# A change to a kernel

A Trainium2 kernel in Tile for eight cores. Each change is traced through the code before it is run; then its result is given, and at the end why.

## The inputs

From the reference program:

~~~python
kernel_name = 'mk_early_fusion_d1_tok_img1024_r4_9262cf'
~~~

The reference program's inputs, by name, type and shape, before any split over the cores:

~~~text
x: bfloat16 [32, 3, 96, 96]
txt: bfloat16 [32, 77, 256]
L0_tok_ln1_g: bfloat16 [768]
L0_tok_ln1_b: bfloat16 [768]
L0_tok_W_proj: bfloat16 [768, 256]
L0_tok_b_proj: bfloat16 [256]
L0_tok_ln2_g: bfloat16 [256]
L0_tok_ln2_b: bfloat16 [256]
L0_tok_cls_token: bfloat16 [1, 1, 256]
L0_tok_pos_emb: bfloat16 [1, 37, 256]
L0_attn_ln_gamma: bfloat16 [256]
L0_attn_ln_beta: bfloat16 [256]
L0_attn_w_qkv: bfloat16 [256, 3072]
L0_attn_w_out: bfloat16 [1024, 256]
L0_ffn_gate_w: bfloat16 [16, 256]
L0_ffn_gate_b: bfloat16 [16]
L0_ffn_We1: bfloat16 [16, 256, 128]
L0_ffn_be1: bfloat16 [16, 128]
L0_ffn_We2: bfloat16 [16, 128, 256]
L0_ffn_be2: bfloat16 [16, 256]
L0_ffn_We3: bfloat16 [16, 256, 128]
L0_ffn_be3: bfloat16 [16, 128]
L0_ffn_ws1: bfloat16 [256, 256]
L0_ffn_bs1: bfloat16 [256]
L0_ffn_ws2: bfloat16 [256, 256]
L0_ffn_bs2: bfloat16 [256]
L0_ffn_ws3: bfloat16 [256, 256]
L0_ffn_bs3: bfloat16 [256]
~~~

## The kernel

This version passes the check below. Lines that stand in the diff are not repeated here, as marked.

~~~python
import numpy as np
import ml_dtypes
import concourse.bass as bass
from concourse import mybir
F32 = mybir.dt.float32
BF = mybir.dt.bfloat16
ACT = mybir.ActivationFunctionType
OP = mybir.AluOpType
AX = mybir.AxisListType
NI = 4
NT = 114
D = 256
NH = 16
NE = 16
TOK = NI * NT
# ... lines 16 to 72 stand in the diff
        we1 = wp.tile([128, NE, 2, 128], BF, name="we1")
        we3 = wp.tile([128, NE, 2, 128], BF, name="we3")
        we2 = wp.tile([128, NE, D], BF, name="we2")
        ws1 = wp.tile([128, 2, D], BF, name="ws1")
        ws3 = wp.tile([128, 2, D], BF, name="ws3")
        ws2 = wp.tile([128, 2, D], BF, name="ws2")
# ... lines 79 to 117 stand in the diff
            r0 += n
# ... lines 119 to 139 stand in the diff
            SY.dma_start(out=t_[:], in_=I[k].rearrange("(t p) n -> p t n", p=128))
        for q4 in range(2):
            e0, e1 = q4 * 8, q4 * 8 + 8
            SY.dma_start(out=we1[:, e0:e1], in_=I["ffn_We1"][e0:e1].rearrange("e (t p) i -> p e t i", p=128))
            SY.dma_start(out=we3[:, e0:e1], in_=I["ffn_We3"][e0:e1].rearrange("e (t p) i -> p e t i", p=128))
# ... lines 145 to 247 stand in the diff
        G.memset(mneg[:], 0.0)
# ... lines 249 to 280 stand in the diff
                for t in range(2):
# ... lines 282 to 308 stand in the diff
            mT = wk.tile([128, TOK], BF, name="mT")
            V.tensor_copy(mT[:], pm[:].rearrange("p i t -> p (i t)"))
            scT = bank("S", [128, 4, 512], bufs=1)
            for hh in range(4):
# ... lines 313 to 322 stand in the diff
                             vb[:, im, g * 4 + hh, :], start=True, stop=True)
                rc = st.tile([NT, 4], F32, name="rc")
                V.reciprocal(rc[:], po[0:NT, :, 64])
                V.tensor_tensor(Ot[:, im, g * 4:g * 4 + 4, :], po[0:NT, :, 0:64],
                                rc[:].unsqueeze(2).to_broadcast([NT, 4, 64]), OP.mult)
                pT = bank("aux", [128, 2, NT], BF)
                for t in range(2):
                    T.transpose(pT[:, t, :],
# ... lines 331 to 336 stand in the diff
        G.memset(xlT[:, :, :, NT:], 0.0)
        lg = ap_.tile([NT, NI, 16], F32, name="lg")
        for im in range(NI):
            pa = bank("mm", [128, 256])
            for kt in range(8):
                T.matmul(pa[:], OT[:, kt, im, :], wo[:, kt, :], start=(kt == 0), stop=(kt == 7))
            V.tensor_tensor(h[:, im, :], h[:, im, :], pa[0:NT], OP.add)
            bs = st.tile([128, 6], F32, name="bs")
# ... lines 345 to 351 stand in the diff
            V.tensor_copy(xh[:, 0], xf[:])
            G.tensor_tensor(xh[:, 1], xf[:], xh[:, 0], OP.subtract)
            for w_, dst in ((0, xfT), (1, xlT)):
                pt = bank("aux", [128, 2, NT], BF)
                for t in range(2):
                    T.transpose(pt[:, t, :], xh[:, w_, t * 128:(t + 1) * 128], ident[0:NT, 0:NT])
                S.copy(dst[:, :, im, 0:NT], pt[:])
            pl = bank("aux", [128, 16])
            n = 0
            for src in (xfT, xlT):
                for t in range(2):
                    T.matmul(pl[:], src[:, t, im, :], gwT[:, t, :], start=(n == 0), stop=(n == 3))
                    n += 1
            V.tensor_copy(lg[:, im, :], pl[0:NT])
        def bc16(t_):
            return t_[:].unsqueeze(2).to_broadcast([NT, NI, 16])
        mx = st.tile([NT, NI], F32, name="mx")
        V.tensor_reduce(mx[:], lg[:], AX.X, OP.max)
        V.tensor_tensor(lg[:], lg[:], bc16(mx), OP.subtract)
        ex = ap_.tile([NT, NI, 16], F32, name="ex")
        S.activation(ex[:], lg[:], ACT.Exp)
        sm = st.tile([NT, NI], F32, name="sm")
        V.tensor_reduce(sm[:], ex[:], AX.X, OP.add)
        V.reciprocal(sm[:], sm[:])
        V.tensor_tensor(ex[:], ex[:], bc16(sm), OP.mult)
        sb = ap_.tile([NT, NI, 16], F32, name="sb")
        V.tensor_tensor(sb[:], ex[:], gb[:].unsqueeze(1).to_broadcast([NT, NI, 16]), OP.add)
        s2 = sb[:].rearrange("p i (q two) -> p (i q) two", two=2)
        psum_ = ap_.tile([NT, NI * 8], F32, name="psum_")
        pmax_ = ap_.tile([NT, NI * 8], F32, name="pmax_")
        V.tensor_tensor(psum_[:], s2[:, :, 0], s2[:, :, 1], OP.add)
        V.tensor_tensor(pmax_[:], s2[:, :, 0], s2[:, :, 1], OP.max)
        a2 = psum_[:].rearrange("p (q two) -> p q two", two=2)
        b2 = pmax_[:].rearrange("p (q two) -> p q two", two=2)
        gs = ap_.tile([NT, NI * 4], F32, name="gs")
        gt = ap_.tile([NT, NI * 4], F32, name="gt")
        V.tensor_tensor(gs[:], a2[:, :, 0], a2[:, :, 1], OP.max)
        V.tensor_tensor(gt[:], b2[:, :, 0], b2[:, :, 1], OP.add)
        V.tensor_tensor(gs[:], gs[:], gt[:], OP.max)
        g2 = gs[:].rearrange("p (q two) -> p q two", two=2)
        hi = ap_.tile([NT, NI * 2], F32, name="hi")
        lo = ap_.tile([NT, NI * 2], F32, name="lo")
        V.tensor_tensor(hi[:], g2[:, :, 0], g2[:, :, 1], OP.max)
        V.tensor_tensor(lo[:], g2[:, :, 0], g2[:, :, 1], OP.min)
        hi2 = hi[:].rearrange("p (i two) -> p i two", two=2)
        lo2 = lo[:].rearrange("p (i two) -> p i two", two=2)
        th = ap_.tile([NT, NI], F32, name="th")
        tl = ap_.tile([NT, NI], F32, name="tl")
        V.tensor_tensor(th[:], hi2[:, :, 0], hi2[:, :, 1], OP.min)
        V.tensor_tensor(tl[:], lo2[:, :, 0], lo2[:, :, 1], OP.max)
        V.tensor_tensor(th[:], th[:], tl[:], OP.max)
        drop = ap_.tile([NT, NI, 4], F32, name="drop")
        V.tensor_tensor(drop[:], gs[:].rearrange("p (i q) -> p i q", q=4),
                        th[:].unsqueeze(2).to_broadcast([NT, NI, 4]), OP.is_lt)
        V.tensor_scalar(drop[:], drop[:], -1e30, None, OP.mult)
        V.tensor_tensor(sb[:].rearrange("p i (q f) -> p (i q) f", f=4),
                        sb[:].rearrange("p i (q f) -> p (i q) f", f=4),
                        drop[:].rearrange("p i q -> p (i q)").unsqueeze(2).to_broadcast([NT, NI * 4, 4]), OP.add)
        cw = ap_.tile([NT, NI, 17], BF, name="cw")
        V.memset(cw[:], 1.0)
        cT = ap_.tile([17, PADC], BF, name="cT")
        G.memset(cT[:, TOK:], 0.0)
        pc4 = bank("aux", [17, NI, NT], BF)
        for im in range(NI):
            t8 = st.tile([NT, 8], F32, name="t8")
            V.max(t8[:], sb[:, im, :])
            V.scalar_tensor_tensor(cw[:, im, 0:16], sb[:, im, :], t8[:, 1:2], ex[:, im, :], OP.is_ge, OP.mult)
            T.transpose(pc4[:, im, :], cw[:, im, :], ident[0:NT, 0:NT])
        V.tensor_copy(cT[:, 0:TOK], pc4[:].rearrange("p i t -> p (i t)"))
        cd = nc.dram_tensor("cd", [16, TOK], BF)
        SY.dma_start(out=cd[:, :], in_=cT[0:16, 0:TOK])
        cB = ap_.tile([128, NE, TOK], BF, name="cB")
        for q4 in range(4):
            SY.dma_start(out=cB[:, q4 * 4:q4 * 4 + 4, :],
# ... lines 426 to 474 stand in the diff
~~~

## The check

Each version is built for the chip and then run in the instruction-level simulator with its race detector on. The run must end, and the outputs must be finite and agree with the reference within bounds. A version can fail by a data race, a semaphore race, a deadlock, NaN or inf, wrong values, a read of memory that it has not written, or a refusal by the build. The simulator fills memory that was never written with NaN and refuses most reads of bytes that still belong to an earlier tile. Tile gives a tile its slot at its first write; tiles of one tag take their slots in the order in which the code first writes them, while other ready work may be reordered; a deadlock over slots is found when the kernel is built. The race detector takes semaphore waits and drains, with what follows from them, as order. Queue order serves between TensorE's matmuls and transposes, except in the row-tile case below; on another engine it does not order a compute instruction's write after an earlier compute instruction's read, whatever the distance. It also counts as data races, when nothing orders them, two engines on one PSUM bank and 32-partition quadrant, reads included; two matmuls from different row tiles of one tiling mode into one bank and quadrant; and two Pool instructions in which different Q7 cores both read or both write the same 16 partitions, the cores being counted from each operand's start partition. A wait on an engine's compute instruction covers its earlier compute instructions. Most reads of SBUF or PSUM bytes last written under another tensor's name are refused, padding included.

## Change 1, to the kernel above

~~~diff
--- before.py
+++ after.py
@@ -16,57 +16,45 @@
 PADC = 472
 EPS = 1e-5
 SHARD = ("core_a", "core_b", "hbm")
-EVEN = list(range(1, 37)) + [0] + list(range(37, 114))
-ODD = list(range(37, 101)) + list(range(1, 37)) + [0] + list(range(101, 114))
-ORDER = [EVEN, ODD]
-P0 = [0, 64]
+ORDER = list(range(1, 37)) + [0] + list(range(37, 114))
+NP = 36
 def input_shard_spec():
     return {"x": (SHARD, None, None, None), "txt": (SHARD, None, None)}
-def _rope_tables():
+def _consts():
     inv = 1.0 / 10000.0 ** (np.arange(0, 64, 2, dtype=np.float64) / 64)
-    cos = np.zeros((128, TOK), np.float32)
-    sin = np.zeros((128, 2, TOK), np.float32)
-    for img in range(NI):
-        ref = np.array(ORDER[img % 2])
-        p = np.maximum(ref - 1, 0).astype(np.float64)
-        ang = inv[:, None] * p[None, :]
-        for h in range(4):
-            cos[32 * h:32 * h + 32, img * NT:(img + 1) * NT] = np.cos(ang)
-            sin[32 * h:32 * h + 32, 0, img * NT:(img + 1) * NT] = -np.sin(ang)
-            sin[32 * h:32 * h + 32, 1, img * NT:(img + 1) * NT] = np.sin(ang)
-    return np.concatenate([cos, sin.reshape(128, 2 * TOK)], axis=1).astype(ml_dtypes.bfloat16)
-def _consts():
-    ident = np.eye(128, dtype=np.float32)
-    sel = np.zeros((128, 128), np.float32)
+    p = np.maximum(np.array(ORDER) - 1, 0).astype(np.float64)
+    ang = np.tile(inv[:, None] * p[None, :], (4, 1))
+    ident = np.eye(128)
+    sel = np.zeros((128, 128))
     sel[::32, :] = 1.0
-    return np.concatenate([ident, sel], axis=1).astype(ml_dtypes.bfloat16)
+    sel2 = np.zeros((128, 128))
+    sel2[100, :] = 1.0
+    parts = [ident, sel, sel2, np.cos(ang), -np.sin(ang), np.sin(ang)]
+    return np.concatenate(parts, axis=1).astype(np.float32).astype(ml_dtypes.bfloat16)
 def kernel(tc, ins, outs):
     nc = tc.nc
     out = outs[0]
     T, V, S, G, SY = nc.tensor, nc.vector, nc.scalar, nc.gpsimd, nc.sync
     I = {k.replace("L0_", ""): v[:] for k, v in ins.items()}
-    rope_d = nc.inline_tensor(_rope_tables(), name="ropetab")
     cst_d = nc.inline_tensor(_consts(), name="csttab")
     with tc.tile_pool(name="w", bufs=1) as wp, \
             tc.tile_pool(name="a", bufs=1) as ap_, \
             tc.tile_pool(name="wk", bufs=2) as wk, \
             tc.tile_pool(name="st", bufs=4) as st, \
             tc.psum_pool(name="ps", bufs=1) as ps:
-        XW = 16 + 72 * 96 + 464
-        x_sb = wp.tile([128, XW], BF, name="x_sb")
-        xsq = wp.tile([128, 460, 2], BF, name="xsq")
-        wpj = wp.tile([128, 6, 256], BF, name="wpj")
-        gW = wp.tile([128, 6, 258], BF, name="gW")
-        g1c = wp.tile([128, 6], BF, name="g1c")
-        g1f = wp.tile([128, 6], F32, name="g1f")
-        b1c = wp.tile([128, 6], BF, name="b1c")
-        b1b = wp.tile([128, 6, 128], BF, name="b1b")
+        x_sb = wp.tile([128, 1152 + 448], BF, name="x_sb")
+        xsq = wp.tile([128, 16 * 72 + 32], BF, name="xsq")
+        wpj = wp.tile([48, 16, 256], BF, name="wpj")
+        gW = wp.tile([128, 16, 258], BF, name="gW")
+        g1c = wp.tile([48, 2, 16], BF, name="g1c")
+        g1f = wp.tile([48, 16], F32, name="g1f")
         ones = wp.tile([128, 128], BF, name="ones")
         hb = wp.tile([NT, NI, D], BF, name="hb")
-        posz = wp.tile([NT, 2, D], BF, name="posz")
-        bc = wp.tile([128, 3, D], BF, name="bc")
-        cst = wp.tile([128, 256], BF, name="cst")
-        rope = wp.tile([128, 3 * TOK], BF, name="rope")
+        posz = wp.tile([NT, D], BF, name="posz")
+        posp = wp.tile([NP, D], BF, name="posp")
+        vec = wp.tile([1, 3, D], BF, name="vec")
+        gbr = wp.tile([1, 16], BF, name="gbr")
+        cst = wp.tile([128, 384 + 3 * NT], BF, name="cst")
         wq = wp.tile([128, 2, 3072], BF, name="wq")
         wr = wp.tile([128, 2, 4, 2, 2, 128], BF, name="wr")
         wo = wp.tile([128, 8, D], BF, name="wo")
@@ -79,39 +67,37 @@
         be2 = wp.tile([17, D], BF, name="be2")
         rows = wp.tile([40, 128], BF, name="rows")
         gw = wp.tile([16, D], BF, name="gw")
-        gb = wp.tile([NT, 16], BF, name="gb")
         ident = cst[:, 0:128]
         osel = cst[:, 128:256]
-        V.memset(x_sb[:, 6912:XW], 0.0)
-        V.memset(hb[0:36, 0::2, :], 0.0)
-        V.memset(hb[64:100, 1::2, :], 0.0)
-        V.memset(posz[:], 0.0)
+        sel2 = cst[:, 256:384]
+        xs = I["x"]
+        wsrc = I["tok_W_proj"].rearrange("(p j c) e -> c p j e", j=16, c=3)
+        V.memset(hb[0:36, :, :], 0.0)
+        G.memset(posz[:], 0.0)
         V.memset(ones[:], 1.0)
         V.memset(gW[:, :, 256:258], 1.0)
-        xs = I["x"]
+        V.memset(x_sb[:, 1152:1600], 1.0)
+        SY.dma_start(out=hb[37:114, :, :], in_=I["txt"].rearrange("b t d -> t b d"))
+        S.dma_start(out=cst[:], in_=cst_d[:])
+        cls = I["tok_cls_token"].rearrange("a b d -> (a b) d")
+        G.dma_start(out=hb[36:37, :, :], in_=cls.unsqueeze(1).to_broadcast([1, NI, D]))
+        G.dma_start(out=posz[36:37, :], in_=I["tok_pos_emb"][0, 0:1])
         with nc.allow_non_contiguous_dma(reason="patch layout"):
-            for sh in range(8):
-                eng = (SY, S, G)[sh % 3]
-                eng.dma_start(
-                    out=x_sb[sh::8, 16 - 2 * sh:16 - 2 * sh + 6912].rearrange("p (n w) -> p n w", w=96),
-                    in_=xs.rearrange("b c (h p) w -> p (b c h) w", p=16))
-            SY.dma_start(out=wpj[:], in_=I["tok_W_proj"].rearrange("(p r) e -> p r e", r=6))
-            G.dma_start(out=g1c[:], in_=I["tok_ln1_g"].rearrange("(p r) -> p r", r=6))
-            G.dma_start(out=b1c[:], in_=I["tok_ln1_b"].rearrange("(p r) -> p r", r=6))
-            txt = I["txt"]
-            te = txt.rearrange("(b two) t d -> two t b d", two=2)
-            SY.dma_start(out=hb[37:114, 0::2, :], in_=te[0])
-            S.dma_start(out=hb[0:64, 1::2, :], in_=te[1, 0:64])
-            S.dma_start(out=hb[101:114, 1::2, :], in_=te[1, 64:77])
-            cls = I["tok_cls_token"].rearrange("a b d -> (a b) d")
-            for par, sl in ((0, 36), (1, 100)):
-                for im in (0, 1):
-                    G.dma_start(out=hb[sl:sl + 1, par + 2 * im, :], in_=cls)
-                G.dma_start(out=posz[sl:sl + 1, par, :], in_=I["tok_pos_emb"][0, 0:1])
-                G.dma_start(out=posz[P0[par]:P0[par] + 36, par, :], in_=I["tok_pos_emb"][0, 1:37])
-            for i, k in enumerate(("tok_b_proj", "tok_ln2_g", "tok_ln2_b")):
-                G.dma_start(out=bc[:, i, :], in_=I[k].unsqueeze(0).to_broadcast([128, D]))
-        S.dma_start(out=cst[:], in_=cst_d[:])
+            for c in range(3):
+                SY.dma_start(out=wpj[c * 16:c * 16 + 16], in_=wsrc[c])
+            for c in range(3):
+                G.dma_start(out=g1c[c * 16:c * 16 + 16, 0, :],
+                            in_=I["tok_ln1_g"].rearrange("(p j c) -> c p j", j=16, c=3)[c])
+            for pr in range(2):
+                for b in range(2):
+                    for c in range(3):
+                        p = pr * 64 + c * 16
+                        (S if pr else SY).dma_start(
+                            out=x_sb[p:p + 16, b * 576:(b + 1) * 576].rearrange("p (h w) -> p h w", w=96),
+                            in_=xs[2 * pr + b, c].rearrange("(h p) w -> p h w", p=16))
+            for c in range(3):
+                G.dma_start(out=g1c[c * 16:c * 16 + 16, 1, :],
+                            in_=I["tok_ln1_b"].rearrange("(p j c) -> c p j", j=16, c=3)[c])
         r0 = 0
         for k, n in (("attn_ln_gamma", 2), ("attn_ln_beta", 2), ("ffn_bs1", 2), ("ffn_bs3", 2)):
             G.dma_start(out=rows[r0:r0 + n], in_=I[k].rearrange("(a b) -> a b", a=n))
@@ -119,21 +105,18 @@
         for k in ("ffn_be1", "ffn_be3"):
             G.dma_start(out=rows[r0:r0 + 16], in_=I[k])
             r0 += 16
+        for i, k in enumerate(("tok_b_proj", "tok_ln2_g", "tok_ln2_b")):
+            G.dma_start(out=vec[:, i, :], in_=I[k].unsqueeze(0))
+        G.dma_start(out=posp[:], in_=I["tok_pos_emb"][0, 1:37])
         qsrc = I["attn_w_qkv"].rearrange("(t p) n -> p t n", p=128)
-        for g in range(4):
+        for g in range(2):
             for o in (0, 1024):
-                SY.dma_start(out=wq[:, :, o + g * 256:o + (g + 1) * 256],
-                             in_=qsrc[:, :, o + g * 256:o + (g + 1) * 256])
-                for t in range(2):
-                    G.tensor_copy(wr[:, o // 1024, g, t].rearrange("p a (h d) -> p a h d", h=4),
-                                  wq[:, t, o + g * 256:o + (g + 1) * 256].rearrange(
-                                      "p (h a d) -> p a h d", h=4, a=2))
-            if g == 0:
-                SY.dma_start(out=rope[:], in_=rope_d[:])
-                SY.dma_start(out=wq[:, :, 2048:3072], in_=qsrc[:, :, 2048:3072])
+                SY.dma_start(out=wq[:, :, o + g * 512:o + (g + 1) * 512],
+                             in_=qsrc[:, :, o + g * 512:o + (g + 1) * 512])
+        SY.dma_start(out=wq[:, :, 2048:3072], in_=qsrc[:, :, 2048:3072])
         SY.dma_start(out=wo[:], in_=I["attn_w_out"].rearrange("(t p) n -> p t n", p=128))
         G.dma_start(out=gw[:], in_=I["ffn_gate_w"])
-        G.dma_start(out=gb[:], in_=I["ffn_gate_b"].unsqueeze(0).to_broadcast([NT, 16]))
+        G.dma_start(out=gbr[:], in_=I["ffn_gate_b"].unsqueeze(0))
         G.dma_start(out=be2[0:16], in_=I["ffn_be2"])
         G.dma_start(out=be2[16:17], in_=I["ffn_bs2"].unsqueeze(0))
         for t_, k in ((ws1, "ffn_ws1"), (ws3, "ffn_ws3"), (ws2, "ffn_ws2")):
@@ -145,103 +128,126 @@
             SY.dma_start(out=we2[:, e0:e1], in_=I["ffn_We2"][e0:e1].rearrange("e p d -> p e d"))
         def bank(tag, shape, dt=F32, bufs=2):
             return ps.tile(shape, dt, name=tag, tag=tag, bufs=bufs)
-        def rstd_of(var, scale, eps, rows_, nm):
-            ebias = epsb[0:rows_, eps]
+        mhalf = wp.tile([128, 1], F32, name="mhalf")
+        V.memset(mhalf[:], -0.5)
+        def rstd_of(var, scale, eps, n, nm):
             r = st.tile([128, 1], F32, name="rs_" + nm, tag="rs_" + nm)
-            S.activation(r[0:rows_], var, ACT.Ln, bias=ebias, scale=scale)
-            S.activation(r[0:rows_], r[0:rows_], ACT.Exp, scale=-0.5)
+            V.tensor_scalar(r[0:n], var, scale, eps, OP.mult, OP.add)
+            G.tensor_tensor(r[0:n], r[0:n], mhalf[0:n], OP.pow)
             return r
-        epst = wp.tile([128, 2], F32, name="epst")
-        V.memset(epst[:, 0:1], EPS)
-        V.memset(epst[:, 1:2], EPS * EPS)
-        class _E:
-            def __getitem__(self, k):
-                return epst[k[0], k[1]:k[1] + 1]
-        epsb = _E()
+        def stats(src, n, scale, eps, nm):
+            bs = st.tile([128, 6], F32, name="bs_" + nm)
+            V.bn_stats(bs[0:n], src)
+            mv = st.tile([128, 2], F32, name="mv_" + nm)
+            V.bn_aggr(mv[0:n], bs[0:n])
+            return mv, rstd_of(mv[0:n, 1:2], scale, eps, n, nm)
+        h = ap_.tile([NT, NI, D], F32, name="h")
+        for im in range(NI):
+            G.tensor_tensor(h[:, im, :], hb[:, im, :], posz[:], OP.add)
         pc = bank("aux", [128, 40], BF)
         T.transpose(pc[:], rows[:], ident[0:40, 0:40])
         cols = wp.tile([128, 40], F32, name="cols")
         V.tensor_copy(cols[:], pc[:])
-        pg = bank("aux", [128, 2, 16], BF)
-        for t in range(2):
-            T.transpose(pg[:, t, :], gw[:, t * 128:(t + 1) * 128], ident[0:16, 0:16])
-        gwT = wp.tile([128, 2, 16], BF, name="gwT")
-        V.tensor_copy(gwT[:], pg[:])
-        h = ap_.tile([NT, NI, D], F32, name="h")
-        for par in range(2):
-            p0 = P0[par]
-            G.tensor_tensor(posz[p0:p0 + 36, par, :], posz[p0:p0 + 36, par, :], bc[p0:p0 + 36, 2, :], OP.add)
+        xT = ap_.tile([128, 2, NI, 128], BF, name="xT")
+        G.memset(xT[:, :, :, NT:], 0.0)
+        def attn_in(im, n, lo):
+            mv, r = stats(h[0:n, im, :], n, 1.0 + EPS, EPS * EPS, "a")
+            xn = wk.tile([NT, D], BF, name="xn")
+            V.tensor_scalar(xn[0:n], h[0:n, im, :], mv[0:n, 0:1], r[0:n], OP.subtract, OP.mult)
+            pt = bank("aux", [128, 2, 128], BF)
+            for t in range(2):
+                T.transpose(pt[:, t, 0:n], xn[0:n, t * 128:(t + 1) * 128], ident[0:n, 0:n])
+            for t in range(2):
+                S.activation(xT[:, t, im, lo:n], pt[:, t, lo:n], ACT.Identity,
+                             bias=cols[:, 2 + t:3 + t], scale=cols[:, t:t + 1])
         for im in range(NI):
-            G.tensor_tensor(h[:, im, :], hb[:, im, :], posz[:, im % 2, :], OP.add)
-        V.tensor_copy(g1f[:], g1c[:])
-        for j in range(6):
-            V.tensor_scalar(gW[:, j, 0:256], wpj[:, j, :], g1f[:, j:j + 1], None, OP.mult)
-        G.tensor_copy(b1b[:], b1c[:].unsqueeze(2).to_broadcast([128, 6, 128]))
-        S.activation(xsq[:], x_sb[:, 16:16 + 7360].rearrange("p (n q) -> p n q", q=16)[:, :, 0:2], ACT.Square)
-        def xpatch(im, r):
-            o = 16 + (im * 3 + r % 3) * 576 + r // 3
-            return x_sb[:, o:o + 1009:16]
-        def sqpatch(im, r):
-            o = (im * 3 + r % 3) * 36
-            return xsq[:, o:o + 64, r // 3]
-        pG = bank("aux", [128, 2, 256])
-        for j in range(6):
-            T.matmul(pG[:, 0, :], ones[:, :], gW[:, j, 0:256], start=(j == 0), stop=(j == 5))
-        for j in range(6):
-            T.matmul(pG[:, 1, :], b1b[:, j, :], wpj[:, j, :], start=(j == 0), stop=(j == 5))
+            attn_in(im, NT, NP)
+        V.tensor_copy(g1f[:], g1c[:, 0, :])
+        for j in range(16):
+            if j % 8 < 5:
+                V.tensor_scalar(gW[0:48, j, 0:256], wpj[:, j, :], g1f[:, j:j + 1], None, OP.mult)
+            else:
+                S.activation(gW[0:48, j, 0:256], wpj[:, j, :], ACT.Copy, scale=g1f[:, j:j + 1])
+            if j % 8 == 7:
+                V.tensor_copy(gW[64:112, j - 7:j + 1, 0:256], gW[0:48, j - 7:j + 1, 0:256])
+        for pr in range(2):
+            p = pr * 64
+            src = x_sb[p:p + 48, 0:1152].rearrange("p (n q) -> p q n", q=16)
+            dst = xsq[p:p + 48, 0:1152].rearrange("p (q n) -> p q n", q=16)
+            if pr:
+                V.tensor_tensor(dst, src, src, OP.mult)
+            else:
+                S.activation(dst, src, ACT.Square)
+            V.memset(xsq[p:p + 48, 1152:], 0.0)
+        pB = bank("aux", [1, 256])
+        for j in range(16):
+            T.matmul(pB[:], g1c[:, 1, j:j + 1], wpj[:, j, :], start=(j == 0), stop=(j == 15))
+        bwh = wp.tile([1, 2, 256], BF, name="bwh")
+        V.tensor_copy(bwh[:, 0], pB[:])
+        V.tensor_tensor(bwh[:, 1], pB[:], bwh[:, 0], OP.subtract)
+        accs = [bank("mm", [128, 257]) for _ in range(2)]
+        for j in range(16):
+            for pr in range(2):
+                for b in range(2):
+                    o = b * 576 + j
+                    T.matmul(accs[pr][64 * b:64 * b + 64, :], x_sb[64 * pr:64 * pr + 48, o:o + 1009:16],
+                             gW[64 * pr:64 * pr + 48, j, 0:257], start=(j == 0), stop=(j == 15))
+        sqs = [bank("aux", [128, 1]) for _ in range(2)]
+        for j in range(16):
+            for pr in range(2):
+                for b in range(2):
+                    o = j * 72 + b * 36
+                    T.matmul(sqs[pr][64 * b:64 * b + 64, :], xsq[64 * pr:64 * pr + 48, o:o + 64],
+                             ones[64 * pr:64 * pr + 48, 0:1], start=(j == 0), stop=(j == 15))
+        g1h = wp.tile([128, 2, 256], BF, name="g1h")
+        V.tensor_copy(g1h[96:128, 0], accs[0][96:128, 0:256])
+        V.tensor_tensor(g1h[96:128, 1], accs[0][96:128, 0:256], g1h[96:128, 0], OP.subtract)
         G1B = wp.tile([128, 256], F32, name="G1B")
         bWB = wp.tile([128, 256], F32, name="bWB")
-        S.copy(G1B[:], pG[:, 0, :])
-        V.tensor_tensor(bWB[:], pG[:, 1, :], bc[:, 0, :], OP.add)
+        g2B = wp.tile([128, 256], F32, name="g2B")
+        posb = wp.tile([NP, 256], F32, name="posb")
+        pbw = bank("S", [128, 4, 512], bufs=1)
+        T.matmul(pbw[:, 0, 0:256], ones[0:1, :], bwh[:, 0], start=True, stop=False)
+        T.matmul(pbw[:, 0, 0:256], ones[0:1, :], bwh[:, 1], start=False, stop=False)
+        T.matmul(pbw[:, 0, 0:256], ones[0:1, :], vec[:, 0], start=False, stop=True)
+        T.matmul(pbw[:, 1, 0:256], ones[0:1, :], vec[:, 1], start=True, stop=True)
+        T.matmul(pbw[0:NP, 2, 0:256], ones[0:1, 0:NP], vec[:, 2], start=True, stop=True)
+        S.copy(bWB[:], pbw[:, 0, 0:256])
+        S.copy(g2B[:], pbw[:, 1, 0:256])
+        V.tensor_tensor(posb[:], pbw[0:NP, 2, 0:256], posp[:], OP.add)
+        for w_ in range(2):
+            T.matmul(pbw[:, 3, 0:256], sel2[96:128, :], g1h[96:128, w_], start=(w_ == 0), stop=(w_ == 1))
+        S.copy(G1B[:], pbw[:, 3, 0:256])
         for pr in range(2):
-            acc = bank("mm", [128, 257])
-            for j in range(6):
-                for par in range(2):
-                    T.matmul(acc[64 * par:64 * par + 64, :], xpatch(2 * pr + par, j), gW[:, j, 0:257],
-                             start=(j == 0), stop=(j == 5))
-            sq = bank("aux", [128, 1])
-            for j in range(6):
-                for par in range(2):
-                    T.matmul(sq[64 * par:64 * par + 64, :], sqpatch(2 * pr + par, j), ones[:, 0:1],
-                             start=(j == 0), stop=(j == 5))
+            acc, sq = accs[pr], sqs[pr]
             nmu = st.tile([128, 1], F32, name="nmu")
             V.tensor_scalar(nmu[:], acc[:, 256:257], -1.0 / 768, None, OP.mult)
             mu2 = st.tile([128, 1], F32, name="mu2")
             V.tensor_tensor(mu2[:], nmu[:], nmu[:], OP.mult)
             var = st.tile([128, 1], F32, name="var")
             V.scalar_tensor_tensor(var[:], sq[:], 1.0 / 768, mu2[:], OP.mult, OP.subtract)
-            V.tensor_scalar(var[:], var[:], 0.0, None, OP.max)
-            r1 = rstd_of(var[:], 1.0, 0, 128, "t1")
+            V.tensor_scalar(var[:], var[:], 0.0, EPS, OP.max, OP.add)
+            r1 = st.tile([128, 1], F32, name="r1")
+            G.tensor_tensor(r1[:], var[:], mhalf[:], OP.pow)
             z = wk.tile([128, 256], F32, name="z")
             V.scalar_tensor_tensor(z[:], G1B[:], nmu[:], acc[:, 0:256], OP.mult, OP.add)
             V.scalar_tensor_tensor(z[:], z[:], r1[:], bWB[:], OP.mult, OP.add)
-            bs = st.tile([128, 6], F32, name="bs")
-            V.bn_stats(bs[:], z[:])
-            mv = st.tile([128, 2], F32, name="mv")
-            V.bn_aggr(mv[:], bs[:])
-            r2 = rstd_of(mv[:, 1:2], 1.0, 0, 128, "t2")
+            mv, r2 = stats(z[:], 128, 1.0, EPS, "t")
             V.tensor_scalar(z[:], z[:], mv[:, 0:1], r2[:], OP.subtract, OP.mult)
-            V.tensor_tensor(z[:], z[:], bc[:, 1, :], OP.mult)
-            for par in range(2):
-                p0 = P0[par]
-                hs = h[p0:p0 + 36, 2 * pr + par, :]
-                V.tensor_tensor(hs, hs, z[p0:p0 + 36, :], OP.add)
-        xT = ap_.tile([128, 2, NI, 128], BF, name="xT")
-        G.memset(xT[:, :, :, NT:], 0.0)
-        for im in range(NI):
-            bs = st.tile([128, 6], F32, name="bs")
-            V.bn_stats(bs[0:NT], h[:, im, :])
-            mv = st.tile([128, 2], F32, name="mv")
-            V.bn_aggr(mv[0:NT], bs[0:NT])
-            r = rstd_of(mv[0:NT, 1:2], 1.0 + EPS, 1, NT, "a")
-            xn = wk.tile([NT, D], BF, name="xn")
-            V.tensor_scalar(xn[:], h[:, im, :], mv[0:NT, 0:1], r[0:NT], OP.subtract, OP.mult)
-            pt = bank("aux", [128, 2, NT], BF)
-            for t in range(2):
-                T.transpose(pt[:, t, :], xn[:, t * 128:(t + 1) * 128], ident[0:NT, 0:NT])
-            for t in range(2):
-                S.activation(xT[:, t, im, 0:NT], pt[:, t, :], ACT.Identity,
-                             bias=cols[:, 2 + t:3 + t], scale=cols[:, t:t + 1])
+            V.tensor_tensor(z[:], z[:], g2B[:], OP.mult)
+            zs = wk.tile([NP, 256], F32, name="zs")
+            S.copy(zs[:], z[64:64 + NP, :])
+            V.tensor_tensor(h[0:NP, 2 * pr, :], z[0:NP, :], posb[:], OP.add)
+            V.tensor_tensor(h[0:NP, 2 * pr + 1, :], zs[:], posb[:], OP.add)
+        pg = bank("aux", [128, 2, 16], BF)
+        for t in range(2):
+            T.transpose(pg[:, t, :], gw[:, t * 128:(t + 1) * 128], ident[0:16, 0:16])
+        gwT = wp.tile([128, 2, 16], BF, name="gwT")
+        V.tensor_copy(gwT[:], pg[:])
+        pgb = bank("aux", [NT, 16])
+        T.matmul(pgb[:], ones[0:1, 0:NT], gbr[:], start=True, stop=True)
+        gb = wp.tile([NT, 16], F32, name="gb")
+        V.tensor_copy(gb[:], pgb[:])
         vb = ap_.tile([NT, NI, NH, 65], BF, name="vb")
         G.memset(vb[:, :, :, 64:65], 1.0)
         mneg = ap_.tile([NT, NI, 128], BF, name="mneg")
@@ -249,32 +255,52 @@
         Ot = ap_.tile([NT, NI, NH, 64], BF, name="Ot")
         OT = ap_.tile([128, 8, NI, 128], BF, name="OT")
         G.memset(OT[:, :, :, NT:], 0.0)
-        cosb = rope[:, 0:TOK].unsqueeze(1).to_broadcast([128, 2, TOK])
-        sinb = rope[:, TOK:].rearrange("p (a t) -> p a t", a=2)
+        cosb = cst[:, 384:384 + NT]
+        sinb = cst[:, 384 + NT:384 + 3 * NT].rearrange("p (a t) -> p a t", a=2)
+        def rope(X, R, lo, hi, pool):
+            n = hi - lo
+            Rv = R[:, :, 0:TOK].rearrange("p a (i t) -> p a i t", t=NT)[:, :, :, lo:hi]
+            cb = cosb[:, lo:hi].unsqueeze(1).unsqueeze(1).to_broadcast([128, 2, NI, n])
+            sb_ = sinb[:, :, lo:hi].unsqueeze(2).to_broadcast([128, 2, NI, n])
+            t2 = wk.tile([128, 2, NI, n], BF, name="t2_%d" % lo)
+            (G if pool else V).tensor_tensor(t2[:], X[:, ::-1], sb_, OP.mult)
+            t1 = wk.tile([128, 2, NI, n], BF, name="t1_%d" % lo)
+            V.tensor_tensor(t1[:], X[:], cb, OP.mult)
+            V.tensor_tensor(Rv, t1[:], t2[:], OP.add)
         def padded(nm, shape, n):
             ts = [ap_.tile(shape, BF, name="%s%d" % (nm, i)) for i in range(n)]
             for t_ in ts:
                 G.memset(t_[:, :, TOK:], 0.0)
             return ts
-        RQ = padded("RQ", [128, 2, PADC], 2)
-        RK = padded("RK", [128, 2, PADC], 2)
+        RQ = padded("RQ", [128, 2, PADC], 4)
+        RK = padded("RK", [128, 2, PADC], 4)
         PTs = padded("PT", [NT, 4, PADC], 2)
-        hcs = [t_[:, 0, :] for t_ in padded("hc", [128, 1, PADC], 4)]
-        def project(g, o):
-            X = wk.tile([128, 2, TOK], BF, name="X")
+        hcs = [ap_.tile([128, 256], BF, name="hc%d" % i) for i in range(4)]
+        for t_ in hcs:
+            G.memset(t_[:, 2 * NT:], 0.0)
+        for o in range(2):
+            for g in range(4):
+                for t in range(2):
+                    G.tensor_copy(wr[:, o, g, t].rearrange("p a (h d) -> p a h d", h=4),
+                                  wq[:, t, o * 1024 + g * 256:o * 1024 + (g + 1) * 256].rearrange(
+                                      "p (h a d) -> p a h d", h=4, a=2))
+        def proj_text(g, o):
+            n = NT - NP
+            X = wk.tile([128, 2, NI, n], BF, name="Xt")
             for ab in range(2):
-                pq = bank("mm", [128, TOK])
-                for t in range(2):
-                    T.matmul(pq[:], wr[:, o // 1024, g, t, ab, :], xT[:, t, :, 0:NT], start=(t == 0), stop=(t == 1))
-                S.copy(X[:, ab, :], pq[:])
-            R = RQ[g % 2] if o == 0 else RK[g % 2]
-            t2 = wk.tile([128, 2, TOK], BF, name="t2")
+                pq = bank("mm", [128, NI, n])
+                for t in range(2):
+                    T.matmul(pq[:], wr[:, o, g, t, ab, :], xT[:, t, :, NP:NT], start=(t == 0), stop=(t == 1))
+                S.copy(X[:, ab], pq[:])
+            rope(X, (RQ, RK)[o][g], NP, NT, True)
+        def proj_patch(g, o):
+            X = wk.tile([128, 2, NI, NP], BF, name="Xp")
+            pq = bank("mm", [128, 2, NI, NP])
             for ab in range(2):
-                G.tensor_tensor(t2[:, ab, :], X[:, 1 - ab, :], sinb[:, ab, :], OP.mult)
-            t1 = wk.tile([128, 2, TOK], BF, name="t1")
-            V.tensor_tensor(t1[:], X[:], cosb, OP.mult)
-            V.tensor_tensor(R[:, :, 0:TOK], t1[:], t2[:], OP.add)
-            return R
+                for t in range(2):
+                    T.matmul(pq[:, ab], wr[:, o, g, t, ab, :], xT[:, t, :, 0:NP], start=(t == 0), stop=(t == 1))
+            S.copy(X[:], pq[:])
+            rope(X, (RQ, RK)[o][g], 0, NP, True)
         def vproj(im):
             for hf in range(2):
                 pv = bank("mm", [128, 512])
@@ -282,27 +308,23 @@
                     T.matmul(pv[:], xT[:, t, im, :],
                              wq[:, t, 2048 + hf * 512:2048 + (hf + 1) * 512], start=(t == 0), stop=(t == 1))
                 S.copy(vb[:, im, hf * 8:hf * 8 + 8, 0:64], pv[0:NT].rearrange("p (h d) -> p h d", d=64))
-        for g in range(4):
-            Q = project(g, 0)
-            K = project(g, 1024)
-            if g == 0:
-                for im in range(NI):
-                    vproj(im)
-            def scores(dst, stat, mov, first):
-                for im in range(NI):
-                    for ab in range(2):
-                        for hh in range(4):
-                            pr = slice(32 * hh, 32 * hh + 32)
-                            T.matmul(dst[:, hh, im * NT:(im + 1) * NT],
-                                     stat[pr, ab, im * NT:im * NT + 128],
-                                     mov[pr, ab, im * NT:(im + 1) * NT],
-                                     start=(first and im == 0 and ab == 0), stop=(ab == 1),
-                                     skip_group_check=True)
+        def scores(dst, stat, mov, first):
+            for im in range(NI):
+                for ab in range(2):
+                    for hh in range(4):
+                        pr = slice(32 * hh, 32 * hh + 32)
+                        T.matmul(dst[:, hh, im * NT:(im + 1) * NT],
+                                 stat[pr, ab, im * NT:im * NT + 128],
+                                 mov[pr, ab, im * NT:(im + 1) * NT],
+                                 start=(first and im == 0 and ab == 0), stop=(ab == 1),
+                                 skip_group_check=True)
+        def att_a(g):
             sc = bank("S", [128, 4, 512], bufs=1)
-            scores(sc, Q, K, True)
+            scores(sc, RQ[g], RK[g], True)
             V.tensor_reduce(
                 mneg[:].rearrange("p i (h c) -> p h i c", c=32)[:, :, :, 0],
                 sc[0:NT, :, 0:TOK].rearrange("p h (i t) -> p h i t", t=NT), AX.X, OP.max, negate=True)
+        def att_b(g):
             pm = bank("aux", [128, NI, NT], BF)
             for im in range(NI):
                 T.transpose(pm[:, im, :], mneg[:, im, :], ident[0:NT, 0:NT])
@@ -313,10 +335,11 @@
                 pr = slice(32 * hh, 32 * hh + 32)
                 T.matmul(scT[:, hh, 0:TOK], osel[pr, :], mT[pr, :], start=True, stop=False,
                          skip_group_check=True)
-            scores(scT, K, Q, False)
+            scores(scT, RK[g], RQ[g], False)
+            S.activation(PTs[g % 2][:, :, 0:TOK], scT[0:NT, :, 0:TOK], ACT.Exp, scale=0.125)
+        def att_d(g, ims):
             PT = PTs[g % 2]
-            S.activation(PT[:, :, 0:TOK], scT[0:NT, :, 0:TOK], ACT.Exp, scale=0.125)
-            for im in range(NI):
+            for im in ims:
                 po = bank("mm", [128, 4, 65])
                 for hh in range(4):
                     T.matmul(po[:, hh, :], PT[:, hh, im * NT:im * NT + 128],
@@ -331,6 +354,24 @@
                                 Ot[:, im, g * 4 + 2 * t:g * 4 + 2 * t + 2, :].rearrange("p h d -> p (h d)"),
                                 ident[0:NT, 0:NT])
                 S.copy(OT[:, 2 * g:2 * g + 2, im, 0:NT], pT[:])
+        for g in range(4):
+            for o in range(2):
+                proj_text(g, o)
+        for im in range(NI):
+            attn_in(im, NP, 0)
+        for o in range(2):
+            proj_patch(0, o)
+        att_a(0)
+        for im in range(NI):
+            vproj(im)
+        att_b(0)
+        for g in range(1, 4):
+            for o in range(2):
+                proj_patch(g, o)
+            att_a(g)
+            att_d(g - 1, range(NI))
+            att_b(g)
+        att_d(3, range(NI))
         xfT = ap_.tile([128, 2, NI, 128], BF, name="xfT")
         xlT = ap_.tile([128, 2, NI, 128], BF, name="xlT")
         G.memset(xfT[:, :, :, NT:], 0.0)
@@ -345,7 +386,7 @@
             V.bn_stats(bs[0:NT], h[:, im, :])
             mv = st.tile([128, 2], F32, name="mv")
             V.bn_aggr(mv[0:NT], bs[0:NT])
-            r = rstd_of(mv[0:NT, 1:2], 1.0, 0, NT, "f")
+            r = rstd_of(mv[0:NT, 1:2], 1.0, EPS, NT, "f")
             xf = wk.tile([NT, D], F32, name="xf")
             V.tensor_scalar(xf[:], h[:, im, :], mv[0:NT, 0:1], r[0:NT], OP.subtract, OP.mult)
             xh = wk.tile([NT, 2, D], BF, name="xh")
@@ -426,49 +467,51 @@
                          in_=cd[:][q4 * 4:q4 * 4 + 4, :].unsqueeze(0).to_broadcast([128, 4, TOK]))
         y = bank("S", [128, 4, 512], bufs=1)
         units = [(None, i) for i in range(2)] + [(e, 0) for e in range(NE)]
-        for n, (e, i) in enumerate(units):
-            p1 = bank("mm", [128, TOK])
-            p3 = bank("aux", [128, TOK])
-            for t in range(2):
-                w1 = ws1[:, t, i * 128:(i + 1) * 128] if e is None else we1[:, e, t, :]
-                T.matmul(p1[:], w1, xfT[:, t, :, 0:NT], start=(t == 0), stop=(t == 1))
-            for t in range(2):
-                w3 = ws3[:, t, i * 128:(i + 1) * 128] if e is None else we3[:, e, t, :]
-                T.matmul(p3[:], w3, xfT[:, t, :, 0:NT], start=(t == 0), stop=(t == 1))
-            bb1 = cols[:, 4 + i:5 + i] if e is None else cols[:, 8 + e:9 + e]
-            bb3 = cols[:, 6 + i:7 + i] if e is None else cols[:, 24 + e:25 + e]
-            s1 = wk.tile([128, TOK], BF, name="s1")
-            S.activation(s1[:], p1[:], ACT.Silu, bias=bb1)
-            hc = hcs[n % 4]
-            if e is None:
-                V.scalar_tensor_tensor(hc[:, 0:TOK], p3[:], bb3, s1[:], OP.add, OP.mult)
-                w2 = ws2[:, i, :]
-            else:
-                u = wk.tile([128, TOK], BF, name="u")
-                V.scalar_tensor_tensor(u[:], p3[:], bb3, s1[:], OP.add, OP.mult)
-                V.tensor_tensor(hc[:, 0:TOK], u[:], cB[:, e, :], OP.mult)
-                w2 = we2[:, e, :]
-            for im in range(NI):
-                T.matmul(y[:, im, 0:256], hc[:, im * NT:im * NT + 128], w2, start=(n == 0), stop=(n == 17))
-            if n == 1:
-                for im in range(NI):
-                    T.matmul(y[:, im, 0:256], cT[:, im * NT:im * NT + 128], be2[:], start=False, stop=False)
-        mine = ap_.tile([128, NI, D], BF, name="mine")
-        V.memset(mine[96:128], 0.0)
-        for im in range(NI):
-            V.tensor_tensor(mine[0:NT, im, :], h[:, im, :], y[0:NT, im, 0:256], OP.add)
-        every = ap_.tile([128, 8, NI * D], BF, name="every")
-        with tc.collective(replica_groups=[list(range(8))], shared_outs=[every[:]], sems=1) as cc:
-            (recv,) = cc.sems
-            cc.remote_dma_broadcast_einops(every[:], mine[:].rearrange("p i d -> p (i d)"),
-                                           remote_sem=recv, repeat="R p f -> S p R f")
-            cc.wait_inc(recv, 16, acquire=[every[:]])
-        ev = every[:].rearrange("p r (b two d) -> p two (r b) d", two=2, d=D)
-        ov = out.rearrange("(rb two) t d -> two t rb d", two=2)
-        SY.dma_start(out=ov[0, 1:37], in_=ev[0:36, 0])
-        S.dma_start(out=ov[0, 0:1], in_=ev[36:37, 0])
-        SY.dma_start(out=ov[0, 37:114], in_=ev[37:114, 0])
-        S.dma_start(out=ov[1, 37:101], in_=ev[0:64, 1])
-        SY.dma_start(out=ov[1, 1:37], in_=ev[64:100, 1])
-        S.dma_start(out=ov[1, 0:1], in_=ev[100:101, 1])
-        S.dma_start(out=ov[1, 101:114], in_=ev[101:114, 1])
+        HT = 2 * NT
+        for hv in range(2):
+            ims = (2 * hv, 2 * hv + 1)
+            for n, (e, i) in enumerate(units):
+                p1 = bank("mm", [128, 2, NT])
+                p3 = bank("aux", [128, 2, NT])
+                for t in range(2):
+                    w1 = ws1[:, t, i * 128:(i + 1) * 128] if e is None else we1[:, e, t, :]
+                    T.matmul(p1[:], w1, xfT[:, t, 2 * hv:2 * hv + 2, 0:NT], start=(t == 0), stop=(t == 1))
+                for t in range(2):
+                    w3 = ws3[:, t, i * 128:(i + 1) * 128] if e is None else we3[:, e, t, :]
+                    T.matmul(p3[:], w3, xfT[:, t, 2 * hv:2 * hv + 2, 0:NT], start=(t == 0), stop=(t == 1))
+                bb1 = cols[:, 4 + i:5 + i] if e is None else cols[:, 8 + e:9 + e]
+                bb3 = cols[:, 6 + i:7 + i] if e is None else cols[:, 24 + e:25 + e]
+                p1f = p1[:].rearrange("p i t -> p (i t)")
+                p3f = p3[:].rearrange("p i t -> p (i t)")
+                s1 = wk.tile([128, HT], BF, name="s1")
+                S.activation(s1[:], p1f, ACT.Silu, bias=bb1)
+                hc = hcs[n % 4]
+                if e is None:
+                    V.scalar_tensor_tensor(hc[:, 0:HT], p3f, bb3, s1[:], OP.add, OP.mult)
+                    w2 = ws2[:, i, :]
+                else:
+                    u = wk.tile([128, HT], BF, name="u")
+                    V.scalar_tensor_tensor(u[:], p3f, bb3, s1[:], OP.add, OP.mult)
+                    V.tensor_tensor(hc[:, 0:HT], u[:], cB[:, e, hv * HT:(hv + 1) * HT], OP.mult)
+                    w2 = we2[:, e, :]
+                for q, im in enumerate(ims):
+                    T.matmul(y[:, im, 0:256], hc[:, q * NT:q * NT + 128], w2, start=(n == 0), stop=(n == 17))
+                if n == 1:
+                    for im in ims:
+                        T.matmul(y[:, im, 0:256], cT[:, im * NT:im * NT + 128], be2[:], start=False, stop=False)
+            mine = ap_.tile([128, 2, D], BF, name="mine%d" % hv)
+            G.memset(mine[96:128], 0.0)
+            for q, im in enumerate(ims):
+                V.tensor_tensor(mine[0:NT, q, :], h[:, im, :], y[0:NT, im, 0:256], OP.add)
+            every = ap_.tile([128, 8, 2 * D], BF, name="every%d" % hv)
+            with tc.collective(replica_groups=[list(range(8))], shared_outs=[every[:]], sems=1) as cc:
+                (recv,) = cc.sems
+                cc.remote_dma_broadcast_einops(every[:], mine[:].rearrange("p i d -> p (i d)"),
+                                               remote_sem=recv, repeat="R p f -> S p R f")
+                cc.wait_inc(recv, 16, acquire=[every[:]])
+            ev = every[:].rearrange("p r (b d) -> p r b d", b=2)
+            ov = out.rearrange("(r four) t d -> four t r d", four=4)
+            for q, im in enumerate(ims):
+                SY.dma_start(out=ov[im, 1:37], in_=ev[0:36, :, q])
+                S.dma_start(out=ov[im, 0:1], in_=ev[36:37, :, q])
+                SY.dma_start(out=ov[im, 37:114], in_=ev[37:114, :, q])
~~~

### Trace

1. Hunks in order.
- Constants: one ORDER for all images; `csttab` becomes ident, sel, sel2, cos, -sin, sin (384+342 columns).
- Tiles: x_sb, xsq, wpj, gW, g1c reshaped; posp, vec, gbr new; rope, bc, b1b gone; DMA loads recut.
- `rstd_of` becomes `V.tensor_scalar` plus `G.tensor_tensor(... OP.pow)`.
- Patch projection: four row/column tiles, pB, accs, sqs, pbw (tags aux, mm, S); h is built from posb.
- `attn_in` runs twice; `rope`, `proj_text`, `proj_patch`; RQ and RK have four tiles each.
- Attention becomes att_a, att_b, att_d.
- FFN in two halves, mine0/1, every0/1, two collectives, new output DMAs.

2. Does the patch layout match the weights? x_sb column is h*96+w = 16n+q for patch n, and the partition is c*16+p. `wsrc` splits "(p j c)" into c, p, j and lands in wpj[c*16+p, j]. Feature (p, q, c) meets weight (p, j=q, c), over K=48 and 16 steps: 768. Closed by `x_sb[64 * pr:64 * pr + 48, o:o + 1009:16]`: b=0, j=0 reads 0..1008; b=1, j=15 reads 591..1599, inside 1600.

3. Who writes columns 1152..1599? `V.memset(x_sb[:, 1152:1600], 1.0)`, on all partitions. For b=1, output columns 36..63 are ones, so accs rows 100..127 hold the column sums of gW, which is G1. sel2 has its ones on row 100, and `sel2[96:128, :]` against g1h[96:128] picks exactly that row; rows 96..99 are finite patches times zero. The hi/lo split keeps fp32 accuracy. For b=0, rows 36..63 see image b=1, finite and unused.

4. xsq: index q*72+n. The last read is j=15, b=1: 1116..1179, below 1184; columns 1152.. are zeroed on both 48-partition groups. Rows 0..35 and 64..99 sum the right squares. Other rows mix squares, but `OP.max, OP.add` clamps and adds EPS, so pow stays finite.

5. gW: row group 64 needs its own copy. At j=7 and j=15, `V.tensor_copy(gW[64:112, j-7:j+1, 0:256], gW[0:48, ...])` writes j 0..7 and 8..15; the ones columns come from the full memset. Start 64 with 48 partitions stays in range. The ACT.Copy scale is a [48,1] pointer; the Trainium skill says ACTIVATE takes per-partition scale pointers.

6. Do two row tiles meet in a PSUM bank? pr=0 uses rows 0..47 and writes accs[0]; pr=1 uses 64..111 and writes accs[1]. These are two live mm tiles, hence two banks. sqs is the same over aux. Within a bank b=0 covers quadrants 0-1 and b=1 covers 2-3. The Trainium skill's PSUM page clears written bits per bank and quadrant, so start at j=0 in one half leaves the other half alone.

7. Slots. aux order: pc, four pt, pB, sqs0, sqs1, pg, pgb. pB is read out into bwh before sqs1 needs that slot, and both sqs are read in the pr loop before pg. mm: two accs, then proj_text after their readers. S: pbw, then sc. Banks: 2+2+4=8. No later first write is needed by an earlier reader, so no cycle.

8. pbw: bank 0 has three K=1 matmuls in one group, bank 1 g2, bank 2 ln2_b on 36 rows, bank 3 the sel2 pair. Row tile 96 writes only bank 3. Each bank is copied out, so sc's reuse waits on those readers.

9. h: hb rows 0..35 zero, 36 cls, 37..113 text; posz is nonzero only in row 36. The first attn_in covers n=114; zero rows give var 0, rstd 1e5, product 0, finite, and only columns 36..113 are written. The pr loop then writes h[0:36] from z (images 2pr) and zs (copied from 64..99), plus posb = ln2_b + pos. The second attn_in writes columns 0..35. Its scale 1+EPS with EPS*EPS equals the old bias column. mhalf is written on 128 rows first.

10. Is pow on Pool legal? Operands are SBUF fp32 starting at partition 0, and Pool does not touch PSUM here. The Trainium skill does not say which ALU operations Pool has; nothing printed refutes it. It stays a residue.

11. rope. `X[:, ::-1]` swaps halves: t2[0]=X1*(-sin), t2[1]=X0*sin, as the removed loop did. cb is [128,2,NI,n] with zero steps; Rv steps 472, 114, 1. Three free dimensions at most. Whether slicing accepts a step of -1 is unprinted; the vector page treats step -1 as an ordinary element step. proj_text fills 36..113 and proj_patch 0..35, so all 456 columns of RQ[g], RK[g] plus the pad are written before scores(g).

12. proj_patch puts two groups in one bank: 288 fp32, 1152 bytes. ab=0 finishes before ab=1's start, which clears bits, not data. Sound.

13. Attention order: att_a(1), att_d(0), att_b(1). PTs[1] is written while PTs[0] is read; mneg is rewritten after transposes of g-1; scT(g-1) was read by Exp before sc(g) takes S.

14. FFN: hc read for q=1 is 114..241, below 256, with 228.. zeroed. cB slice is hv*228. y banks 0,1 belong to hv=0 and 2,3 to hv=1, each with start at n=0. cT at im=3 ends at 470 of 472.

15. mine: Pool zeroes rows 96..127, then V writes 0..113, which Tile orders. every is [128,8,512] and matches mine's 512 columns. ov[im] is [114,8,256], and ev[0:36,:,q] is [36,8,256]; image 4r+im is right. Each collective has its own sems entry and its own every; the wait stays 16 for one broadcast. How two contexts share semaphores is not printed.

16. Space in bytes. wp: 88,432. ap_: h, xT, vb, mneg, Ot, OT 31,872; RQ/RK 15,104; PT 7,552; hc 2,048; xfT/xlT 4,096; routing with cT 2,392; cB 14,592; mine and every 18,432; sum 96,088. wk: 11,904*2=23,808. st about 2,200. Total near 210,500, with 32-byte padding near 210,800. The Trainium skill's SBUF page leaves about 208 KiB. It fits, by about 2 KiB.

17. Bias and gate: g1c[:,1,j] against wpj gives b·W in row 0, hi/lo into bwh, then K=1 broadcast plus b_proj. gb from pgb is bf16-exact in fp32, 114 rows.

18. Weighing: no certain fault is found. Residues are Pool pow, the negative slice, the 2 KiB space margin and the second collective. The riskiest new access is the patch-sum read past the images, closed by `V.memset(x_sb[:, 1152:1600], 1.0)`. The forecast is that the version passes; a refusal by the build would be the next likeliest result.

Verdict before the run: it passes the check (chance of passing: 77 in 100).

### Result

The version passed the check.

## Why change 1 passed

A near version read memory that it had not written, or went out of bounds:

~~~text
concourse.bass_interp.WorkerFailure: Worker process crashed during simulation: 1 (exit code 1), 2 (exit code 1), 3 (exit code 1), 4 (exit code 1), 5 (exit code 1), 6 (exit code 1), 7 (exit code 1), 8 (exit code 1)
Worker 1 raised RuntimeError: Attempt to read data for sbuf tensor hc0_542 (id: 91) accessed memory that's partially uninitialized
(The other workers' errors are in this exception's `raised`, and on stderr.)
~~~

From that version to this one:

~~~diff
--- before.py
+++ after.py
@@ -276,5 +276,7 @@
         RK = padded("RK", [128, 2, PADC], 4)
         PTs = padded("PT", [NT, 4, PADC], 2)
-        hcs = [t_[:, 0, :] for t_ in padded("hc", [128, 1, 480], 4)]
+        hcs = [ap_.tile([128, 256], BF, name="hc%d" % i) for i in range(4)]
+        for t_ in hcs:
+            G.memset(t_[:, 2 * NT:], 0.0)
         for o in range(2):
             for g in range(4):
~~~

The FFN now runs in halves of two images, and each `hc` receives only columns 0..227 (`hc[:, 0:HT]`, HT = 228). The matmul still takes 128 columns per image: `hc[:, q * NT:q * NT + 128]` reads 0..127 for q=0 and 114..241 for q=1. Columns 228..241 therefore need another writer. That is `G.memset(t_[:, 2 * NT:], 0.0)` on the 256-column tile, which zeroes 228..255 once. No later write touches them, so reuse through `hcs[n % 4]` keeps them.

The near version took its tiles from `padded("hc", [128, 1, 480], 4)`, whose memset starts at `TOK:`. It zeroed 456..479, the pad of the four-image layout, and left 228..455 without a writer. Its message names `hc0_542` as "partially uninitialized". That tile first serves n=0, and only the q=1 read crosses column 228.

The deciding rule comes from the message: a matmul's read of SBUF bytes that were never written is refused, even where the results are discarded. Here columns 228..241 yield rows 114..127 of `y`, and `mine` takes only `y[0:NT, im, 0:256]`. On a chip the near version would likely do no harm (not run).

The trace in hindsight. The forecast was right. Step 14 decided the case: it counted the read 114..241, the width 256 and the zeroed columns from 228, which is where the near version broke. Step 18 ranked the `x_sb` tail as the riskiest access instead; that tail is sound too, but the near version's run points at `hc`.

One remark in step 3 says too much: two bf16 pieces keep about 16 of fp32's 24 significant bits, so the hi/lo split comes near fp32 accuracy without keeping it. The verdict did not rest on it. 

The pass settles, for the checker, the doubts left in steps 10, 11, 15 and 16: the `OP.pow` on Pool, the slice `X[:, ::-1]`, two collectives with `sems=1` each, and a space margin of about 2 KiB. Steps 10, 11 and 15 had rested on builder behaviour that is not printed. For the chip these remain not run.

To carry over. When a loop is split so that a shared tile holds fewer columns, recount the widest padded read (last offset plus 128) against the new written width, and check that the pad's memset begins where the new data ends rather than at the old layout's end.
